# A change to a kernel

A Trainium2 kernel in raw Bass. Each change is traced through the code before it is run; then its result is given, and at the end why.

## The kernel

This version passes the check below. Parts that the changes do not touch are left out, as marked.

~~~python
from contextlib import ExitStack
import numpy as np
import concourse.bass as bass
from concourse import mybir
F32 = mybir.dt.float32
I32 = mybir.dt.int32
U32 = mybir.dt.uint32
ALU = mybir.AluOpType
ACT = mybir.ActivationFunctionType
AX = mybir.AxisListType
N, D = 3125, 256
P = 125
NT = N // P
GT = 5
NG = NT // GT
GN = GT * P
KC = D // 128
# ... lines 18 to 22 left out
NTE = -(-E // TE)
# ... lines 24 to 26 left out
GH = 4
HD = D // GH
GW = HD + 2
GD = GH * GW
IG = 4
BSTEPS = 7
# ... lines 33 to 46 left out
WEIGH, SUM, ADD = 10, 11, 12
AHEAD = 3
SLOPE = 0.2
LOW = -float(2 ** 100)
MH, MD = 8, 32
FF = 1024
# ... lines 53 to 59 stand in the diff
        self._nc, self._all = nc, {}
    def __getitem__(self, name):
        if name not in self._all:
            self._all[name] = self._nc.alloc_semaphore(name=name)
# ... lines 64 to 72 left out
def layer_norm(v, s, tag, n, src, dst, st, mv, ve, rstd):
    v.sem_inc(s[tag + "_seen"], 1)
    for j in range(GT):
        v.bn_stats(st[:, j, :], src(j)).then_inc(s[tag + "_stats"], 1)
    v.wait_ge(s[tag + "_stats"], GT * n + GT)
    v.sem_inc(s[tag + "_seen"], 1)
    for j in range(GT):
        v.bn_aggr(mv[:, j, :], st[:, j, :]).then_inc(s[tag + "_aggr"], 1)
    v.wait_ge(s[tag + "_aggr"], GT * n + GT)
    v.tensor_scalar(ve[:, :], mv[:, :, 1], EPS, None, ALU.add).then_inc(s[tag + "_vareps"], 1)
    v.wait_ge(s[tag + "_rstd"], n + 1)
    for j in range(GT):
        v.tensor_scalar(dst(j), src(j), mv[:, j, 0:1], rstd[:, j:j + 1],
                        ALU.subtract, ALU.mult).then_inc(s[tag + "_out"], 1)
def rstd_side(p, s, tag, n, ve, rstd, mhalf):
    p.wait_ge(s[tag + "_vareps"], n + 1)
    p.tensor_tensor(rstd[:, :], ve[:, :], mhalf[:, :], ALU.pow).then_inc(s[tag + "_rstd"], 1)
def all_stats(v, s, tag, src, st, mv, ve, ready=None):
    for t in range(NT):
        if ready and t % GT == 0:
            ready(t // GT)
        v.bn_stats(st[:, t, :], src(t)).then_inc(s[tag + "_stats"], 1)
    v.wait_ge(s[tag + "_stats"], NT)
    for t in range(NT):
        v.bn_aggr(mv[:, t, :], st[:, t, :]).then_inc(s[tag + "_aggr"], 1)
    v.wait_ge(s[tag + "_aggr"], NT)
    v.tensor_scalar(ve[:, :], mv[:, :, 1], EPS, None, ALU.add).then_inc(s[tag + "_vareps"], 1)
    v.wait_ge(s[tag + "_rstd"], 1)
def normalised(v, s, tag, g, src, dst, mv, rstd):
    for t in range(g * GT, (g + 1) * GT):
        v.tensor_scalar(dst(t), src(t), mv[:, t, 0:1], rstd[:, t:t + 1], ALU.subtract, ALU.mult).then_inc(s[tag + "_out"], 1)
def row(x, g, j):
    return x[:, g * GT + j, :] if isinstance(g, int) else x[:, bass.ds(g * GT + j, 1), :].rearrange("p a d -> p (a d)")
def picked(a, l):
    if isinstance(l, int):
        return a[l]
    return a[bass.ds(l, 1)].rearrange("a b c -> (a b) c" if len(a.shape) == 3 else "a b -> (a b)")
def mixer(nc, s, XS, ident, w, xg_d, x, xn_d, sums_d, xx_d):
    with ExitStack() as c:
        def sb(name, shape, dt=F32):
            return c.enter_context(nc.sbuf_tensor(name, shape, dt))
# ... lines 114 to 126 stand in the diff
        w2 = sb("m_w2", [128, FC, D])
        ln1 = sb("m_ln1", [128, 2, KC])
        ln2 = sb("m_ln2", [128, 2, KC])
        b1 = sb("m_b1", [128, FC])
        bias = sb("m_bias", [P, 2, D])
        ones = sb("m_ones", [128, 128])
        st = sb("m_st", [P, GT, 6])
        mv = sb("m_mv", [P, GT, 2])
# ... lines 135 to 154 stand in the diff
        pH = ps("m_pH", [128, 4, 512])
        pO0 = ps("m_pO0", [128, 512])
# ... lines 157 to 170 stand in the diff
            def load_attn(l):
                for i, name in enumerate(("Wq", "Wk", "Wv")):
                    sp.dma_start(wqkv[:, :, i * D:(i + 1) * D], chunked(picked(w[name], l))).then_inc(s["m_attn_w"], 16)
                sp.dma_start(wo[:, :, :], chunked(picked(w["Wo"], l))).then_inc(s["m_attn_w"], 16)
                sp.dma_start(ln1[:, 0, :], picked(w["ln1_g"], l)).then_inc(s["m_attn_w"], 16)
                sp.dma_start(ln1[:, 1, :], picked(w["ln1_b"], l)).then_inc(s["m_attn_w"], 16)
# ... lines 177 to 186 left out
            with sp.Fori(0, DEPTH - 1) as l:
                sp.wait_ge(s["m_o_out"], PER_O * l + OUT_ATTN(NG - 2) + GT + 2)
                load_attn(l + 1)
                sp.wait_ge(s["m_o_out"], PER_O * l + PER_O + 2)
                load_ff(l + 1)
        @block.gpsimd
        def _(p):
            p.memset(mhalf[:, :], -0.5).then_inc(s["m_const"], 1)
            p.memset(ones[:, :], 1.0).then_inc(s["m_const"], 1)
# ... lines 196 to 202 stand in the diff
            def parts_of(g):
                rows = slice(g * GN, (g + 1) * GN) if isinstance(g, int) else bass.ds(g * GN, GN)
                for n, a in enumerate((x, xn_d, sums_d)):
                    p.dma_start(parts[:, n, :, :], a[rows, :].rearrange("(t p) d -> p t d", p=P)).then_inc(s["m_parts"], 16)
            def summed(g, n):
                p.wait_ge(s["m_parts"], 48 * n + 48)
                p.sem_inc(s["m_seen"], 1)
                p.tensor_tensor(parts[:, 0, :, :], parts[:, 0, :, :], parts[:, 1, :, :], ALU.add).then_inc(s["m_sum"], 1)
                p.wait_ge(s["m_sum"], 2 * n + 1)
                p.tensor_tensor(parts[:, 0, :, :], parts[:, 0, :, :], parts[:, 2, :, :], ALU.add).then_inc(s["m_sum"], 1)
                p.wait_ge(s["m_sum"], 2 * n + 2)
# ... lines 214 to 233 stand in the diff
        @block.tensor
        def _(pe):
            def cols(g, j):
                return slice((g * GT + j) * P, (g * GT + j + 1) * P) if isinstance(g, int) else bass.ds((g * GT + j) * P, P)
            def transposes(n, src, ready, count, outs):
                pe.wait_ge(s[ready], count)
                pe.wait_ge(s["m_t_out"], n + 1)
                pe.wait_ge(s["m_o_out"], outs + 2)
                for k in range(KC):
# ... lines 243 to 273 stand in the diff
                    o = pO[(j + parity) % 2][0:P, :]
                    if (j + parity) % 2:
                        pe.wait_ge(s["m_t_out"], t_out + 1)
                    pe.wait_ge(s["m_o_out"], PER_O * l + base + j + 1)
# ... lines 278 to 280 left out
            def attn_out(l, g, base, parity):
                t_out = PER_T * l + FILL_Q[4] + 1 if g < 2 else T2(l, g - 1) + 1
                out_rows(l, base, parity, lambda k, j: HT[:, k, cols(g, j)], MO, KC, t_out)
            def mlp_out(l, g, base, parity):
                pe.wait_ge(s["m_gelu"], FC * (NG * l + g) + FC + 2)
                out_rows(l, base, parity, lambda k, j: HID[:, k, j * P:(j + 1) * P], w2, FC,
                         T2(l, min(g + 1, NG - 1)) + 1)
            def hidden(l, g):
                pe.wait_ge(s["m_t_out"], T2(l, g) + 2)
                for f in range(FC):
                    b = 2 * (f % 2)
                    pe.wait_ge(s["m_gelu"], FC * (NG * l + g) + f + 1)
                    for h, (at, n) in enumerate(HALVES):
                        for k in range(KC):
                            ins = pe.matmul(pH[:, b + h, 0:n], w1[:, k, f * 128:(f + 1) * 128], H2[:, k, at:at + n],
                                            start=(k == 0), stop=(k == KC - 1))
                    ins.then_inc(s["m_hid"], 1)
            pe.wait_ge(s["m_const"], 3)
# ... lines 299 to 331 stand in the diff
                for m in range(KC):
                    pe.wait_ge(s["m_o_out"], PER_O * l + m + 1)
                    pe.matmul(pO[m], CT[:, m, :], wo[:, m, :], start=True, stop=True).then_inc(s["m_o_full"], 1)
# ... lines 335 to 365 stand in the diff
                    for f in range(FC):
                        b = 2 * (f % 2)
                        a.wait_ge(s["m_hid"], FC * (NG * l + g) + f + 1)
                        for h, (at, n) in enumerate(HALVES):
                            ins = a.activation(HID[:, f, at:at + n], pH[:, b + h, 0:n], ACT.Gelu, bias=b1[:, f:f + 1])
                        ins.then_inc(s["m_gelu"], 1)
        @block.vector
        def _(v):
            def norm(n, src, dst):
                layer_norm(v, s, "m_ln", n, src, dst, st, mv, ve, rstd)
            def out_transposed(n, dst, ln=None):
                v.wait_ge(s["m_t_full"], n + 1)
                for k in range(KC):
                    o = dst(k).rearrange("p (j q) -> p j q", j=GT)
                    i = pT[:, GT * k:GT * k + GT, 0:P]
                    if ln is None:
                        ins = v.tensor_copy(o, i)
                    else:
                        ins = v.tensor_scalar(o, i, ln[:, 0, k:k + 1], ln[:, 1, k:k + 1], ALU.mult, ALU.add)
# ... lines 385 to 417 stand in the diff
                v.wait_ge(s["m_biased"], 2 * NG * l + n + 1)
                v.sem_inc(s["m_bias_seen"], 1)
                for j in range(GT):
                    v.wait_ge(s["m_o_full"], PER_O * l + base + j + 1)
                    x = row(XS, g, j)
                    v.tensor_tensor(x, x, pO[(j + parity) % 2][0:P, :], ALU.add).then_inc(s["m_o_out"], 1)
# ... lines 424 to 479 stand in the diff
                    v.tensor_scalar(MO[:, m, :], pO[m], rk[:, m:m + 1], None, ALU.mult).then_inc(s["m_o_out"], 1)
# ... lines 481 to 496 stand in the diff
                with v.Fori(1, NG - 1) as g:
# ... lines 498 to 504 stand in the diff
    with ExitStack() as keep:
        def kept(name, shape, dt=F32):
            return keep.enter_context(nc.sbuf_tensor(name, shape, dt))
# ... lines 508 to 512 left out
        with ExitStack() as c:
# ... lines 514 to 520 left out
            st = c.enter_context(nc.sbuf_tensor("p_st", [P, NT, 6], F32))
            mv = c.enter_context(nc.sbuf_tensor("p_mv", [P, NT, 2], F32))
            ve = c.enter_context(nc.sbuf_tensor("p_ve", [P, NT], F32))
            rstd = c.enter_context(nc.sbuf_tensor("p_rstd", [P, NT], F32))
            mhalf = c.enter_context(nc.sbuf_tensor("p_mhalf", [P, NT], F32))
            pT = c.enter_context(nc.psum_tensor("p_pT", [128, 12, 128], F32))
            pP = c.enter_context(nc.psum_tensor("p_pP", [128, 2, 2, 512], F32))
            def sb(name, shape, dt=F32):
                return c.enter_context(nc.sbuf_tensor(name, shape, dt))
# ... lines 530 to 568 left out
            def _(sp):
                sp.dma_start(ends_i[:, 0, :], g["dstT"][0:1, 0:NTE].broadcast_to([NW, NTE])).then_inc(s["i_ends"], 16)
                sp.dma_start(ends_i[:, 1, :], g["dstT"][TE - 1:TE, 0:NTE].broadcast_to([NW, NTE])).then_inc(s["i_ends"], 16)
                for q in range(2):
                    sp.dma_start(XS[:, q * GT:(q + 1) * GT, :], x[q * GN:(q + 1) * GN, :].rearrange("(t p) d -> p t d", p=P)).then_inc(s[f"p_x{q}"], 16)
# ... lines 574 to 591 left out
                sp.dma_start(xn_d.rearrange("(t p) d -> p t d", p=P), XS[:, :, :]).then_inc(s["p_stored"], 16)
# ... lines 593 to 620 left out
            def _(a):
                for q in range(2, NG):
                    a.dma_start(XS[:, q * GT:(q + 1) * GT, :], x[q * GN:(q + 1) * GN, :].rearrange("(t p) d -> p t d", p=P)).then_inc(s[f"p_x{q}"], 16)
# ... lines 624 to 631 left out
            def _(p):
                p.memset(mhalf[:, :], -0.5).then_inc(s["p_const"], 1)
# ... lines 634 to 645 left out
                for k in range(CH):
                    at = bass.IndirectOffsetOnAxis(ap=tile_i[:, k:k + 1], axis=0)
                    p.indirect_dma_start(out=dst_i[:, k, :], out_offset=None, in_=g["dst"], in_offset=at).then_inc(s["i_dst"], 16)
                    p.indirect_dma_start(out=src_i[:, k, :], out_offset=None, in_=g["src"], in_offset=at).then_inc(s["i_src"], 16)
                    if k == 4:
                        rstd_side(p, s, "p_ln", 0, ve, rstd, mhalf)
                for k in range(CH):
                    at = bass.IndirectOffsetOnAxis(ap=tile_i[:, k:k + 1], axis=0)
# ... lines 654 to 658 left out
            def _(pe):
# ... lines 660 to 662 left out
                pe.matmul(pN[:, NW:2 * NW], wide[:, 0, :], ident[0:NW, 0:NW], start=True, stop=True)
                pe.matmul(pN[:, 2 * NW:3 * NW], wide[:, 1, :], ident[0:NW, 0:NW], start=True, stop=True).then_inc(s["i_tab"], 1)
                for q in range(NG):
# ... lines 666 to 668 left out
                    for k in range(KC):
                        for j in range(GT):
                            ins = pe.transpose(pT[:, GT * k + j, 0:P], XS[:, GT * q + j, k * 128:(k + 1) * 128], ident[0:P, 0:P])
# ... lines 672 to 675 left out
                for w in range(NW):
# ... lines 677 to 684 left out
                    if 0 <= n < 2 * CH:
# ... lines 686 to 689 left out
                        pe.transpose(pX[n % 2], t[:, n % CH, :], ident[:, :]).then_inc(s["i_x"], 1)
                pe.wait_ge(s["i_any"], 2)
                pe.transpose(pN[0:2 * CH, 0:128], anyb[:, :, :].rearrange("p n c -> p (n c)"), ident[:, :]).then_inc(s["i_any_turned"], 1)
            @block.vector
            def _(v):
# ... lines 695 to 705 left out
                then(v.tensor_reduce(counts[:, :], below[:, :, :], AX.X, ALU.add))
                then(v.tensor_tensor(nitems[:, :], counts[:, 0:1], counts[:, 1:2], ALU.subtract))
                then(v.tensor_scalar(evens[:, :], evens[:, :], nitems[:, 0:1], 2.0, ALU.is_lt, ALU.mult))
                then(v.tensor_reduce(nitems[:, :], evens[:, :], AX.X, ALU.add))
                v.tensor_scalar(wide[:, 0, :], one28[:, :], nitems[:, 0:1], None, ALU.mult).then_inc(s["i_wide"], 1)
                v.tensor_scalar(wide[:, 1, :], one28[:, :], counts[:, 1:2], None, ALU.mult).then_inc(s["i_wide"], 1)
# ... lines 712 to 733 left out
                for t in range(NT):
                    if t % GT == 0:
                        v.wait_ge(s[f"p_x{t // GT}"], 16)
                    v.bn_stats(st[:, t, :], XS[:, t, :]).then_inc(s["p_ln_stats"], 1)
                v.wait_ge(s["p_ln_stats"], NT)
                for t in range(NT):
                    v.bn_aggr(mv[:, t, :], st[:, t, :]).then_inc(s["p_ln_aggr"], 1)
                v.wait_ge(s["p_ln_aggr"], NT)
                v.tensor_scalar(ve[:, :], mv[:, :, 1], EPS, None, ALU.add).then_inc(s["p_ln_vareps"], 1)
# ... lines 743 to 763 left out
                v.tensor_tensor(dl[:, :, :], dst_f[:, :, :], base[:, :].unsqueeze(2).broadcast_to([128, CH, TE]), ALU.subtract).then_inc(s["i_dl"], 1)
                v.wait_ge(s["p_linear"], 1)
                half = by_head(attx[:, :])
                beside = (ok[:, 1, :, :], dst_f[:, :, :])
                def between(w):
# ... lines 769 to 775 left out
                    elif w == 3:
                        v.wait_ge(s["i_inside"], 2)
                        v.tensor_tensor(ok[:, 0, :, :], ok[:, 0, :, :], ok[:, 1, :, :], ALU.mult).then_inc(s["i_inside"], 1)
                    elif w == 4:
                        v.wait_ge(s["i_inside"], 3)
                        v.wait_ge(s["i_next"], 1)
                        v.tensor_tensor(ok[:, 0, :, :], ok[:, 0, :, :], dst_f[:, :, :], ALU.mult).then_inc(s["i_key"], 1)
# ... lines 783 to 799 left out
                    elif FLAGS + 2 <= w < FLAGS + 4:
                        n = w - FLAGS - 2
                        v.wait_ge(s["i_unlike"], n + 1)
                        v.tensor_scalar(beside[n], beside[n], LOW, None, ALU.mult).then_inc(s["i_breaks"], 1)
# ... lines 804 to 819 left out
        with ExitStack() as mid:
            ACC = mid.enter_context(nc.sbuf_tensor("g_acc", [WN, NW, MW], F32))
            with ExitStack() as c:
                def sb(name, shape, dt=F32):
                    return c.enter_context(nc.sbuf_tensor(name, shape, dt))
# ... lines 825 to 842 left out
                OH = sb("b_oh", [TE, 2, IG, WN])
# ... lines 844 to 946 left out
                def _(pe):
                    def slot(i, base, t):
# ... lines 949 to 1009 left out
                        elif tau == 4:
                            pe.wait_ge(s["c_fade"], n)
                            row = OH[0:1, (t - SUM) % 2, 0, :]
# ... lines 1013 to 1018 left out
                def _(a):
                    def slot(i, base, t):
# ... lines 1021 to 1030 left out
                        if exists(base, t, -WEIGH):
                            ts = (t - WEIGH) % RING
                            of, m = PCX[:, ts // BSTEPS, :, :, :], M[:, t % 2, :, :]
                            first = IG * (ts % BSTEPS)
# ... lines 1035 to 1150 left out
            with ExitStack() as c:
                def sb(name, shape, dt=F32):
                    return c.enter_context(nc.sbuf_tensor(name, shape, dt))
# ... lines 1154 to 1159 left out
                S = sb("e_s", [WN, NW, D])
# ... lines 1161 to 1232 left out
                def _(v):
# ... lines 1234 to 1273 left out
                    for n in range(2):
                        at = slice(n * HALF, (n + 1) * HALF)
                        half = S[:, at, :]
                        hd = half.rearrange("p w (h d) -> p w h d", h=GH)
                        summed = ACC[:, at, 0:GD].rearrange("p w (h d) -> p w h d", h=GH)[:, :, :, 0:HD]
# ... lines 1279 to 1285 left out
BS = 256
# ... lines 1287 to 1290 left out
def experts(nc, s, XS, ident, w, out, xg_d, y_d, xx_d):
    with ExitStack() as c:
        def sb(name, shape, dt=F32):
            return c.enter_context(nc.sbuf_tensor(name, shape, dt))
        def ps(name, shape):
            return c.enter_context(nc.psum_tensor(name, shape, F32))
        HT = sb("f_ht", [128, KC, N])
# ... lines 1298 to 1303 left out
        HID = sb("f_hid", [128, 2, FC, BS])
# ... lines 1305 to 1310 left out
        ones = sb("f_ones", [P, P])
        st = sb("f_st", [P, NT, 6])
        mv = sb("f_mv", [P, NT, 2])
        ve = sb("f_ve", [P, NT])
        rstd = sb("f_rstd", [P, NT])
        mhalf = sb("f_mhalf", [P, NT])
# ... lines 1317 to 1335 left out
        before = sb("f_before", [P, BLOCKS, EXPERTS])
# ... lines 1337 to 1341 left out
        pH = ps("f_pH", [128, 4, 512])
# ... lines 1343 to 1359 left out
        def _(sp):
# ... lines 1361 to 1373 left out
            for g in range(NG):
                tiles, nodes = slice(g * GT, (g + 1) * GT), slice(g * GN, (g + 1) * GN)
# ... lines 1376 to 1554 left out
        def _(v):
# ... lines 1556 to 1563 left out
            def whole(g):
                tiles = XS[:, g * GT:(g + 1) * GT, :]
# ... lines 1566 to 1682 left out
def gps_layer(nc, a, out):
    with ExitStack() as c:
        zone = c.enter_context(nc.sbuf_tensor("XS", [128, NT * D], F32))
        XS = zone[0:P, :].rearrange("p (t d) -> p t d", d=D)
        ident = c.enter_context(nc.sbuf_tensor("ident", [128, 128], F32))
# ... lines 1688 to 1712 left out
def laid_out(inputs):
    a = {n: np.asarray(v) for n, v in inputs.items()}
    tiles = NTE + 1
# ... lines 1716 to 1745 left out
~~~

## The check

Each version is built for the chip and then run in the instruction-level simulator with its race detector on. The run must end, and the outputs must be finite and agree with the reference within bounds. A version can fail by a data race, a semaphore race, a deadlock, NaN or inf, wrong values, a read of memory that it has not written, or a refusal by the build. The simulator fills memory that was never written with NaN and refuses most reads of bytes that still belong to an earlier tile.

## Change 1, to the kernel above

~~~diff
--- before.py
+++ after.py
@@ -53,7 +53,6 @@
 FC = FF // 128
 QK_SCALE = float(MD) ** -0.25
 EPS = 1e-5
-LOWEST = -3.0e38
 CONSTS = 2
 class Names:
     def __init__(self, nc):
@@ -114,13 +113,13 @@
         def ps(name, shape):
             return c.enter_context(nc.psum_tensor(name, shape, F32))
         KK = sb("m_kk", [P, NT, D])
-        VV = sb("m_vv", [P, NT, D])
+        KE = sb("m_ke", [P, NT, D])
         HT = sb("m_ht", [128, KC, N])
         H2 = sb("m_h2", [128, KC, GN])
         N2 = sb("m_n2", [P, GT, D])
         HID = sb("m_hid", [128, FC, GN])
         QE = sb("m_qe", [P, 2, GT, D])
-        QN = sb("m_qn", [P, GT, D])
+        QH = HID[0:P, :, :].rearrange("p f n -> p (f n)")[:, 0:3 * GT * D].rearrange("p (g j d) -> p g j d", g=3, d=D)
         wqkv = sb("m_wqkv", [128, KC, 3 * D])
         wo = sb("m_wo", [128, KC, D])
         w1 = sb("m_w1", [128, KC, FF])
@@ -135,20 +134,23 @@
         ve = sb("m_ve", [P, GT])
         rstd = sb("m_rstd", [P, GT])
         mhalf = sb("m_mhalf", [P, NT])
-        st0 = sb("m_st0", [P, NT, 6])
-        mv0 = sb("m_mv0", [P, NT, 2])
-        ve0 = sb("m_ve0", [P, NT])
-        rstd0 = sb("m_rstd0", [P, NT])
+        st0 = sb("m_st0", [P, NG - 1, GT, 6])
+        mv0 = sb("m_mv0", [P, NG - 1, GT, 2])
+        ve0 = sb("m_ve0", [P, NG - 1, GT])
+        rstd0 = sb("m_rstd0", [P, NG - 1, GT])
         zero = sb("m_zero", [128, D])
         parts = sb("m_parts", [P, 3, GT, D])
-        qmax = sb("m_qmax", [P, GT, MH])
+        qmax = sb("m_qmax", [P, GT * MH])
         qsum = sb("m_qsum", [P, GT * MH])
-        qrec = sb("m_qrec", [P, GT * MH])
+        qrec = sb("m_qrec", [P, NG, GT * MH])
         KM = sb("m_kmax", [P, D])
-        KG = sb("m_kgroup", [P, D])
+        KG = sb("m_kgroup", [P, 2, D])
         KS = sb("m_ksum", [P, GT, D])
+        KX = KS
         kcol = sb("m_kcol", [128, KC])
         kdiag = sb("m_kdiag", [128, KC, 128])
+        KH = sb("m_kh", [128, KC, D])
+        KB = sb("m_kb", [128, KC, D])
         CT = sb("m_ct", [128, KC, 128])
         rk = sb("m_rk", [128, KC])
         MO = sb("m_mo", [128, KC, D])
@@ -157,14 +159,21 @@
         pT = ps("m_pT", [128, 12, 128])
         pO = (pO0[:, 0:D], pT[:, 10:12, :].rearrange("p a b -> p (a b)"))
         block = c.enter_context(nc.Block())
+        def queries(g):
+            return QE[:, g, :, :] if g < 2 else QH[:, g - 2, :, :]
+        def by_heads(a):
+            return a.rearrange("p j (h d) -> p (j h) d", h=MH)
         PER_T, PER_O = 15, 52
-        FILL_Q = (4, 6, 7, 8, 9)
-        FILL_LN1 = (0, 1, 2, 3, 5)
+        FILL_LN1 = (0, 1, 2, 3, 4)
+        FILL_Q = (5, 6, 7, 8, 9)
+        LN1_DONE = (5, 15, 25, 35, 40)
+        TILES = 2 * NT
+        ROWS_OF = lambda u: (u + 2) % 4
         T2 = lambda l, g: PER_T * l + 10 + g
         OUT_FIRST, OUT_LAST = 2, 47
         OUT_ATTN = lambda g: 7 + 10 * g
         OUT_MLP = lambda g: 12 + 10 * g
-        KM_STEPS = NG + 1
+        KX_STEPS = NG + 2
         ATTN_DMAS, FF_DMAS = 7, 6
         @block.sync
         def _(sp):
@@ -196,7 +205,8 @@
             p.memset(CT[:, :, :], 0.0).then_inc(s["m_const"], 1)
             p.memset(zero[:, :], 0.0).then_inc(s["m_zero"], 1)
             p.wait_ge(s["m_const"], 3)
-            rstd_side(p, s, "m_ln0", 0, ve0, rstd0, mhalf)
+            for g in range(NG - 1):
+                rstd_side(p, s, "m_ln0", g, ve0[:, g, :], rstd0[:, g, :], mhalf[:, 0:GT])
             p.wait_ge(s["m_zero"], 1)
             p.dma_start(xg_d.rearrange("(c p) d -> p c d", p=128),
                         zero[:, :].unsqueeze(1).broadcast_to([128, xg_d.shape[0] // 128, D])).then_inc(s["m_zeroed"], 16)
@@ -214,20 +224,33 @@
                 p.sem_inc(s["m_seen"], 1)
                 rows = slice(g * GN, (g + 1) * GN) if isinstance(g, int) else bass.ds(g * GN, GN)
                 p.dma_start(xx_d[rows, :].rearrange("(t p) d -> p t d", p=P), parts[:, 0, :, :]).then_inc(s["m_xx"], 16)
-            parts_of(NG - 1)
-            summed(NG - 1, 0)
-            p.wait_ge(s["m_xx"], 16)
+            parts_of(0)
+            summed(0, 0)
             with p.Fori(0, DEPTH) as l:
+                rstd_side(p, s, "m_ln", 2 * NG * l, ve, rstd, mhalf[:, 0:GT])
                 p.wait_ge(s["m_xx"], 16 * l + 16)
                 p.sem_inc(s["m_seen"], 1)
-                parts_of(l)
-                summed(l, l + 1)
-                for g in range(1, NG):
+                parts_of(l + 1)
+                def q_norm(g):
+                    p.wait_ge(s["m_qrec"], NG * l + g + 1)
+                    q = by_heads(queries(g))
+                    p.tensor_tensor(q, q, qrec[:, g, :].unsqueeze(2).broadcast_to([P, GT * MH, MD]), ALU.mult).then_inc(s["m_qn"], 1)
+                def k_sum(g):
                     p.wait_ge(s["m_kexp"], NG * l + g + 1)
                     if g > 1:
                         p.wait_ge(s["m_ks"], (NG - 1) * l + g - 1)
-                    p.tensor_tensor(KS[:, :, :], KK[:, 0:GT, :] if g == 1 else KS[:, :, :], KK[:, g * GT:(g + 1) * GT, :], ALU.add).then_inc(s["m_ks"], 1)
-                with p.Fori(0, 2 * NG) as n:
+                    p.tensor_tensor(KS[:, :, :], KE[:, 0:GT, :] if g == 1 else KS[:, :, :], KE[:, g * GT:(g + 1) * GT, :], ALU.add).then_inc(s["m_ks"], 1)
+                q_norm(0)
+                k_sum(1)
+                q_norm(1)
+                k_sum(2)
+                summed(l + 1, l + 1)
+                q_norm(2)
+                k_sum(3)
+                q_norm(3)
+                k_sum(4)
+                q_norm(4)
+                with p.Fori(1, 2 * NG) as n:
                     rstd_side(p, s, "m_ln", 2 * NG * l + n, ve, rstd, mhalf[:, 0:GT])
             p.wait_ge(s["m_xx"], 16 * NG)
             p.wait_ge(s["m_zeroed"], 16)
@@ -243,31 +266,41 @@
                     for j in range(GT):
                         ins = pe.transpose(pT[:, GT * k + j, 0:P], src(j)[:, k * 128:(k + 1) * 128], ident[0:P, 0:P])
                 ins.then_inc(s["m_t_full"], 1)
-            def qkv(l, g, tiles):
+            def projected(l, n, g, tiles):
+                if n == 0:
+                    pe.wait_ge(s["m_t_out"], PER_T * l + FILL_LN1[g] + 2)
                 for j in tiles:
-                    t = NT * l + g * GT + j
-                    b = 2 * ((g * GT + j) % 2)
-                    pe.wait_ge(s["m_qkv_act"], t + (g == 0 and j == 0))
-                    pe.wait_ge(s["m_qkv_dve"], t + (g == 0 and j == 0))
+                    u = NT * n + g * GT + j
+                    if u >= 4:
+                        pe.wait_ge(s["m_kq_act"], TILES * l + u - 3)
                     for k in range(KC):
-                        pe.matmul(pH[0:P, b, 0:256], HT[:, k, cols(g, j)], wqkv[:, k, 0:256], start=(k == 0), stop=(k == KC - 1))
-                    for k in range(KC):
-                        ins = pe.matmul(pH[0:P, b + 1, 0:512], HT[:, k, cols(g, j)], wqkv[:, k, 256:768],
+                        ins = pe.matmul(pH[0:P, ROWS_OF(u), 0:D], HT[:, k, cols(g, j)], wqkv[:, k, (1 - n) * D:(2 - n) * D],
                                         start=(k == 0), stop=(k == KC - 1))
-                    ins.then_inc(s["m_qkv_full"], 1)
-            def context(l, g, first, last):
+                    ins.then_inc(s["m_kq_full"], 1)
+            def context(l, g, first, last, q_turned):
                 pe.wait_ge(s["m_kexp"], NG * l + g + 1)
                 for j in range(GT):
                     f, e = first and j == 0, last and j == GT - 1
-                    k_, v_ = row(KK, g, j), row(VV, g, j)
+                    n_, k_ = row(KK, g, j), row(KE, g, j)
+                    for m in range(KC):
+                        ins = pe.matmul(pH[:, m, 0:D], n_[:, m * 128:(m + 1) * 128], k_, start=f, stop=e)
+                if last:
+                    ins.then_inc(s["m_moment"], 1)
+                    pe.wait_ge(s["m_kq_act"], TILES * l + TILES)
+                    pe.wait_ge(s["m_ks"], (NG - 1) * l + NG - 1)
+                    for j in range(GT):
+                        ins = pe.matmul(pH[:, 2, 0:D], ones[0:P, :], KS[:, j, :], start=(j == 0), stop=(j == GT - 1))
+                    ins.then_inc(s["m_ksums"], 1)
+                    q_turned(NG - 1)
+                    for m in range(KC):
+                        for j in range(GT):
+                            pe.matmul(pO0[:, m:m + 1], KS[:, j, m * 128:(m + 1) * 128], ones[0:P, 0:1], start=(j == 0), stop=(j == GT - 1))
+                    pe.wait_ge(s["m_kh"], KC * l + KC)
                     for m in range(KC):
                         half = slice(m * 128, (m + 1) * 128)
-                        pe.matmul(pH[:, m, 0:128], v_[:, half], k_[:, half], start=f, stop=e)
-                if last:
-                    pe.wait_ge(s["m_ks"], (NG - 1) * l + NG - 1)
-                    for m in range(KC):
-                        for j in range(GT):
-                            ins = pe.matmul(pH[:, 2 + m, 0:1], KS[:, j, m * 128:(m + 1) * 128], ones[0:P, 0:1], start=(j == 0), stop=(j == GT - 1))
+                        for k in range(KC):
+                            ins = pe.matmul(pH[:, 3, half], wqkv[:, k, 512 + m * 128:512 + (m + 1) * 128], KH[:, k, half],
+                                            start=(k == 0), stop=(k == KC - 1))
                     ins.then_inc(s["m_ctx"], 1)
             def out_rows(l, base, parity, lhs, rhs, chunks, t_out):
                 for j in range(GT):
@@ -299,33 +332,52 @@
             with pe.Fori(0, DEPTH) as l:
                 pe.wait_ge(s["m_attn_w"], 16 * ATTN_DMAS * l + 16 * ATTN_DMAS)
                 def ln1_turned(g):
-                    transposes(PER_T * l + FILL_LN1[g], lambda j: row(KK, g, j), "m_ln_out", 50 * l + 25, PER_O * l)
+                    transposes(PER_T * l + FILL_LN1[g], lambda j: row(KK, g, j), "m_ln_out", 50 * l + LN1_DONE[g], PER_O * l)
                 def q_turned(g):
-                    transposes(PER_T * l + FILL_Q[g], lambda j: QN[:, j, :], "m_qn", NG * l + g + 1, PER_O * l)
+                    transposes(PER_T * l + FILL_Q[g], lambda j: queries(g)[:, j, :], "m_qn", NG * l + g + 1, PER_O * l)
+                def k_max_turned():
+                    pe.wait_ge(s["m_kmax"], l + 1)
+                    for k in range(KC):
+                        ins = pe.transpose(pO0[:, k * 128:k * 128 + P], KM[:, k * 128:(k + 1) * 128], ident[0:P, 0:P])
+                    ins.then_inc(s["m_kturned"], 1)
+                def k_max_rows():
+                    pe.wait_ge(s["m_kdiag"], KC * l + KC)
+                    for k in range(KC):
+                        ins = pe.matmul(pO0[0:P, 256 + k * 128:256 + (k + 1) * 128], ones[:, 0:P], kdiag[:, k, :], start=True, stop=True)
+                    ins.then_inc(s["m_kmax_rows"], 1)
                 ln1_turned(0)
                 ln1_turned(1)
-                for g in range(NG):
-                    qkv(l, g, (0, 1))
-                    if g + 2 < NG:
-                        ln1_turned(g + 2)
-                    qkv(l, g, (2, 3))
-                    if g:
-                        q_turned(g - 1)
-                    qkv(l, g, (4,))
-                pe.wait_ge(s["m_kmax"], KM_STEPS * l + NG + 1)
-                for k in range(KC):
-                    ins = pe.transpose(pO0[:, k * 128:k * 128 + P], KM[:, k * 128:(k + 1) * 128], ident[0:P, 0:P])
-                ins.then_inc(s["m_kturned"], 1)
-                pe.wait_ge(s["m_kdiag"], KC * l + KC)
-                for k in range(KC):
-                    ins = pe.matmul(pO0[0:P, 256 + k * 128:256 + (k + 1) * 128], ones[:, 0:P], kdiag[:, k, :], start=True, stop=True)
-                ins.then_inc(s["m_kmax_rows"], 1)
-                pe.wait_ge(s["m_qkv_act"], NT * l + NT + 1)
-                pe.wait_ge(s["m_qkv_dve"], NT * l + NT + 1)
-                for g in range(NG):
-                    if g == NG - 1:
-                        q_turned(4)
-                    context(l, g, g == 0, g == NG - 1)
+                projected(l, 0, 0, (0, 1))
+                ln1_turned(2)
+                projected(l, 0, 0, (2, 3, 4))
+                projected(l, 0, 1, (0, 1))
+                ln1_turned(3)
+                projected(l, 0, 1, (2, 3, 4))
+                projected(l, 0, 2, (0, 1))
+                ln1_turned(4)
+                projected(l, 0, 2, (2, 3, 4))
+                projected(l, 0, 3, range(GT))
+                projected(l, 0, 4, range(GT))
+                projected(l, 1, 0, (0, 1, 2, 3))
+                k_max_turned()
+                projected(l, 1, 0, (4,))
+                projected(l, 1, 1, (0,))
+                k_max_rows()
+                projected(l, 1, 1, (1, 2, 3, 4))
+                projected(l, 1, 2, range(GT))
+                projected(l, 1, 3, (0, 1, 2))
+                q_turned(0)
+                projected(l, 1, 3, (3, 4))
+                projected(l, 1, 4, range(GT))
+                q_turned(1)
+                pe.wait_ge(s["m_kq_act"], TILES * l + TILES - 2)
+                context(l, 0, True, False, q_turned)
+                context(l, 1, False, False, q_turned)
+                q_turned(2)
+                context(l, 2, False, False, q_turned)
+                context(l, 3, False, False, q_turned)
+                q_turned(3)
+                context(l, 4, False, True, q_turned)
                 pe.wait_ge(s["m_ct"], 8 * l + 8)
                 pe.wait_ge(s["m_t_out"], PER_T * l + FILL_Q[4] + 2)
                 pe.wait_ge(s["m_ksub"], NG * l + NG)
@@ -335,31 +387,54 @@
                 pe.wait_ge(s["m_o_out"], PER_O * l + 4)
                 attn_out(l, 0, OUT_FIRST, 0)
                 attn_out(l, 1, OUT_ATTN(0), 1)
-                transposes(T2(l, 0), lambda j: N2[:, j, :], "m_ln_out", 50 * l + 30, PER_O * l + OUT_ATTN(0) + GT)
+                transposes(T2(l, 0), lambda j: N2[:, j, :], "m_ln_out", 50 * l + 45, PER_O * l + OUT_ATTN(0) + GT)
                 pe.wait_ge(s["m_ff_w"], 16 * FF_DMAS * l + 16 * FF_DMAS)
                 for g in range(NG - 1):
                     if g:
                         attn_out(l, g + 1, OUT_ATTN(g), 1)
                     hidden(l, g)
-                    transposes(T2(l, g + 1), lambda j: N2[:, j, :], "m_ln_out", 50 * l + 10 * g + 35, PER_O * l + OUT_ATTN(g) + GT)
+                    transposes(T2(l, g + 1), lambda j: N2[:, j, :], "m_ln_out", 50 * l + 10 * g + 50, PER_O * l + OUT_ATTN(g) + GT)
                     mlp_out(l, g, OUT_MLP(g), 0)
                 hidden(l, NG - 1)
                 mlp_out(l, NG - 1, OUT_LAST, 1)
         @block.scalar
         def _(a):
             with a.Fori(0, DEPTH) as l:
+                def rows_out(n, g, tiles):
+                    for j in tiles:
+                        u = NT * n + g * GT + j
+                        a.wait_ge(s["m_kq_full"], TILES * l + u + 1)
+                        a.activation(queries(g)[:, j, :] if n else row(KE, g, j), pH[0:P, ROWS_OF(u), 0:D], ACT.Copy).then_inc(s["m_kq_act"], 1)
+                def q_exp(g):
+                    a.wait_ge(s["m_qless"], NG * l + g + 1)
+                    a.activation(queries(g), queries(g), ACT.Exp, scale=QK_SCALE).then_inc(s["m_qexp"], 1)
+                def k_exp(g):
+                    a.wait_ge(s["m_ksub"], NG * l + g + 1)
+                    kg = KE[:, g * GT:(g + 1) * GT, :]
+                    a.activation(kg, kg, ACT.Exp, scale=QK_SCALE).then_inc(s["m_kexp"], 1)
                 for g in range(NG):
-                    for j in range(GT):
-                        b = 2 * ((g * GT + j) % 2)
-                        a.wait_ge(s["m_qkv_full"], NT * l + g * GT + j + 1)
-                        a.activation(row(KK, g, j), pH[0:P, b + 1, 0:256], ACT.Copy)
-                        a.activation(row(VV, g, j), pH[0:P, b + 1, 256:512], ACT.Copy).then_inc(s["m_qkv_act"], 1)
-                    a.wait_ge(s["m_qkv_dve"], NT * l + g * GT + GT + 1)
-                    a.activation(QE[:, g % 2, :, :], QE[:, g % 2, :, :], ACT.Exp, scale=QK_SCALE).then_inc(s["m_qexp"], 1)
-                with a.Fori(0, NG) as g:
-                    a.wait_ge(s["m_ksub"], NG * l + g + 1)
-                    kg = KK[:, bass.ds(g * GT, GT), :]
-                    a.activation(kg, kg, ACT.Exp, scale=QK_SCALE).then_inc(s["m_kexp"], 1)
+                    rows_out(0, g, range(GT))
+                rows_out(1, 0, range(GT))
+                rows_out(1, 1, (0, 1, 2, 3))
+                q_exp(0)
+                rows_out(1, 1, (4,))
+                k_exp(0)
+                rows_out(1, 2, (0, 1))
+                k_exp(1)
+                rows_out(1, 2, (2, 3))
+                q_exp(1)
+                rows_out(1, 2, (4,))
+                rows_out(1, 3, (0, 1, 2))
+                k_exp(2)
+                rows_out(1, 3, (3,))
+                q_exp(2)
+                rows_out(1, 3, (4,))
+                rows_out(1, 4, (0, 1, 2))
+                k_exp(3)
+                rows_out(1, 4, (3, 4))
+                q_exp(3)
+                k_exp(4)
+                q_exp(4)
                 a.wait_ge(s["m_ff_w"], 16 * FF_DMAS * l + 16 * FF_DMAS)
                 with a.Fori(0, NG) as g:
                     a.wait_ge(s["m_o_full"], PER_O * l + 10 * g + 7)
@@ -385,33 +460,37 @@
                 ins.then_inc(s["m_t_out"], 1)
             def group_cols(g):
                 return lambda k: HT[:, k, g * GN:(g + 1) * GN] if isinstance(g, int) else HT[:, k, bass.ds(g * GN, GN)]
-            def q_tile(l, g, j):
-                t = NT * l + g * GT + j
-                b = 2 * ((g * GT + j) % 2)
-                v.wait_ge(s["m_qkv_full"], t + 1)
-                q = pH[0:P, b, 0:256].rearrange("p (h d) -> p h d", h=MH)
-                v.tensor_reduce(qmax[:, j, :], q, AX.X, ALU.max).then_inc(s["m_qmax"], 1)
-                v.wait_ge(s["m_qmax"], t + 1)
-                v.tensor_tensor(QE[:, g % 2, j, :].rearrange("p (h d) -> p h d", h=MH), q,
-                                qmax[:, j, :].unsqueeze(2).broadcast_to([P, MH, MD]), ALU.subtract).then_inc(s["m_qkv_dve"], 1)
+            def q_less(l, g):
+                v.wait_ge(s["m_kq_act"], TILES * l + NT + g * GT + GT)
+                v.tensor_reduce(qmax[:, :], by_heads(queries(g)), AX.X, ALU.max).then_inc(s["m_qmax"], 1)
+                v.wait_ge(s["m_qmax"], NG * l + g + 1)
+                v.tensor_tensor(by_heads(queries(g)), by_heads(queries(g)), qmax[:, :].unsqueeze(2).broadcast_to([P, GT * MH, MD]),
+                                ALU.subtract).then_inc(s["m_qless"], 1)
             def k_max(l, g):
-                v.wait_ge(s["m_qkv_act"], NT * l + g * GT + GT + 1)
-                kg = KK[:, g * GT:(g + 1) * GT, :] if isinstance(g, int) else KK[:, bass.ds(g * GT, GT), :]
-                v.tensor_reduce(KG[:, :], kg.rearrange("p j d -> p d j"), AX.X, ALU.max).then_inc(s["m_kgroup"], 1)
-                v.wait_ge(s["m_kgroup"], NG * l + g + 1)
-                v.wait_ge(s["m_kmax"], KM_STEPS * l + g + 1)
-                v.tensor_tensor(KM[:, :], KM[:, :], KG[:, :], ALU.max).then_inc(s["m_kmax"], 1)
-            def q_exp(g):
-                return QE[:, g % 2, :, :].rearrange("p j (h d) -> p (j h) d", h=MH)
+                v.wait_ge(s["m_kq_act"], TILES * l + g * GT + GT)
+                if g > 1:
+                    v.wait_ge(s["m_kx"], KX_STEPS * l + g - 1)
+                v.tensor_tensor(KX[:, :, :], KE[:, 0:GT, :] if g == 1 else KX[:, :, :], KE[:, g * GT:(g + 1) * GT, :], ALU.max).then_inc(s["m_kx"], 1)
+            def k_max_folded(l, n):
+                v.wait_ge(s["m_kx"], KX_STEPS * l + NG - 2 + n)
+                a, b = ((KX[:, 0:2, :], KX[:, 2:4, :]), (KX[:, 0, :], KX[:, 1, :]), (KX[:, 0, :], KX[:, 4, :]))[n]
+                v.tensor_tensor(a, a, b, ALU.max).then_inc(s["m_kx"], 1)
+            def k_max_last(l):
+                v.wait_ge(s["m_kq_act"], TILES * l + NT)
+                last = KE[:, (NG - 1) * GT:, :]
+                v.tensor_tensor(KG[:, :, :], last[:, 0:2, :], last[:, 2:4, :], ALU.max).then_inc(s["m_kgroup"], 1)
+                v.wait_ge(s["m_kx"], KX_STEPS * l + NG + 1)
+                v.tensor_tensor(KX[:, 0, :], KX[:, 0, :], last[:, 4, :], ALU.max).then_inc(s["m_kx"], 1)
+                v.wait_ge(s["m_kgroup"], 2 * l + 1)
+                v.tensor_tensor(KG[:, 0, :], KG[:, 0, :], KG[:, 1, :], ALU.max).then_inc(s["m_kgroup"], 1)
+                v.wait_ge(s["m_kgroup"], 2 * l + 2)
+                v.wait_ge(s["m_kx"], KX_STEPS * l + KX_STEPS)
+                v.tensor_tensor(KM[:, :], KX[:, 0, :], KG[:, 0, :], ALU.max).then_inc(s["m_kmax"], 1)
             def q_sum(l, g):
                 v.wait_ge(s["m_qexp"], NG * l + g + 1)
-                v.tensor_reduce(qsum[:, :], q_exp(g), AX.X, ALU.add).then_inc(s["m_qsum"], 1)
+                v.tensor_reduce(qsum[:, :], by_heads(queries(g)), AX.X, ALU.add).then_inc(s["m_qsum"], 1)
                 v.wait_ge(s["m_qsum"], NG * l + g + 1)
-                v.reciprocal(qrec[:, :], qsum[:, :]).then_inc(s["m_qrec"], 1)
-            def q_norm(l, g):
-                v.wait_ge(s["m_qrec"], NG * l + g + 1)
-                v.tensor_tensor(QN[:, :, :].rearrange("p j (h d) -> p (j h) d", h=MH), q_exp(g),
-                                qrec[:, :].unsqueeze(2).broadcast_to([P, GT * MH, MD]), ALU.mult).then_inc(s["m_qn"], 1)
+                v.reciprocal(qrec[:, g, :], qsum[:, :]).then_inc(s["m_qrec"], 1)
             def add_rows(l, g, base, parity, which, n):
                 x = XS[:, g * GT:(g + 1) * GT, :] if isinstance(g, int) else XS[:, bass.ds(g * GT, GT), :]
                 v.tensor_tensor(x, x, bias[:, which, :].unsqueeze(1).broadcast_to([P, GT, D]), ALU.add).then_inc(s["m_biased"], 1)
@@ -424,56 +503,93 @@
             def norm_after(l, g, n, base, dst):
                 v.wait_ge(s["m_o_out"], PER_O * l + base + GT + 2)
                 norm(n, lambda j: row(XS, g, j), dst)
-            for name, k in (("m_t_out", 1), ("m_o_out", 2), ("m_gelu", 2), ("m_qkv_act", 1), ("m_qkv_dve", 1)):
+            for name, k in (("m_t_out", 1), ("m_o_out", 2), ("m_gelu", 2)):
                 v.sem_inc(s[name], k)
-            all_stats(v, s, "m_ln0", lambda t: XS[:, t, :], st0, mv0, ve0)
-            for g in range(NG):
-                normalised(v, s, "m_ln0", g, lambda t: XS[:, t, :], lambda t: KK[:, t, :], mv0, rstd0)
-            v.wait_ge(s["m_ln0_out"], NT)
-            v.sem_inc(s["m_ln_out"], NT)
+            def first_stats(g):
+                for j in range(GT):
+                    v.bn_stats(st0[:, g, j, :], XS[:, g * GT + j, :]).then_inc(s["m_ln0_stats"], 1)
+                v.wait_ge(s["m_ln0_stats"], GT * g + GT)
+                for j in range(GT):
+                    v.bn_aggr(mv0[:, g, j, :], st0[:, g, j, :]).then_inc(s["m_ln0_aggr"], 1)
+                v.wait_ge(s["m_ln0_aggr"], GT * g + GT)
+                v.tensor_scalar(ve0[:, g, :], mv0[:, g, :, 1], EPS, None, ALU.add).then_inc(s["m_ln0_vareps"], 1)
+            def first_norm(g):
+                v.wait_ge(s["m_ln0_rstd"], g + 1)
+                if g:
+                    v.sem_inc(s["m_ln_out"], GT)
+                for j in range(GT):
+                    v.tensor_scalar(row(KK, g, j), XS[:, g * GT + j, :], mv0[:, g, j, 0:1], rstd0[:, g, j:j + 1],
+                                    ALU.subtract, ALU.mult).then_inc(s["m_ln_out"], 1)
+            first_stats(0)
+            for g in range(1, NG - 1):
+                first_stats(g)
+                first_norm(g - 1)
+            first_norm(NG - 2)
             with v.Fori(0, DEPTH) as l:
                 v.wait_ge(s["m_attn_w"], 16 * ATTN_DMAS * l + 16 * ATTN_DMAS)
-                v.memset(KM[:, :], LOWEST).then_inc(s["m_kmax"], 1)
-                out_transposed(PER_T * l + FILL_LN1[0], group_cols(0), ln1)
-                out_transposed(PER_T * l + FILL_LN1[1], group_cols(1), ln1)
-                for g in range(NG):
-                    q_tile(l, g, 0)
-                    if g:
-                        k_max(l, g - 1)
-                    q_tile(l, g, 1)
-                    if g:
-                        q_sum(l, g - 1)
-                    if g + 2 < NG:
-                        out_transposed(PER_T * l + FILL_LN1[g + 2], group_cols(g + 2), ln1)
-                    q_tile(l, g, 2)
-                    if g:
-                        q_norm(l, g - 1)
-                    q_tile(l, g, 3)
-                    if g:
-                        out_transposed(PER_T * l + FILL_Q[g - 1], group_cols(g - 1))
-                    q_tile(l, g, 4)
-                k_max(l, 4)
+                def ln1_out(g):
+                    out_transposed(PER_T * l + FILL_LN1[g], group_cols(g), ln1)
+                def q_out(g):
+                    out_transposed(PER_T * l + FILL_Q[g], group_cols(g))
+                def k_less(g):
+                    if g == 0:
+                        v.wait_ge(s["m_kmax_rows"], l + 1)
+                        v.sem_inc(s["m_k_seen"], 1)
+                    kg = KE[:, g * GT:(g + 1) * GT, :]
+                    v.tensor_tensor(kg, kg, pO0[0:P, 256:512].unsqueeze(1).broadcast_to([P, GT, D]), ALU.subtract).then_inc(s["m_ksub"], 1)
+                ln1_out(0)
+                ln1_out(1)
+                v.wait_ge(s["m_o_out"], PER_O * l + 2)
+                norm(2 * NG * l, lambda j: row(XS, NG - 1, j), lambda j: row(KK, NG - 1, j))
+                ln1_out(2)
+                ln1_out(3)
+                k_max(l, 1)
+                ln1_out(4)
+                k_max(l, 2)
+                k_max(l, 3)
+                for n in range(3):
+                    k_max_folded(l, n)
+                k_max_last(l)
                 v.wait_ge(s["m_kturned"], l + 1)
                 v.tensor_reduce(kcol[:, :], pO0[:, 0:D].rearrange("p (k n) -> p k n", k=KC)[:, :, 0:P], AX.X, ALU.max).then_inc(s["m_kcol"], 1)
                 v.wait_ge(s["m_kcol"], l + 1)
                 for k in range(KC):
                     v.tensor_scalar(kdiag[:, k, :], ident[:, :], kcol[:, k:k + 1], None, ALU.mult).then_inc(s["m_kdiag"], 1)
-                v.wait_ge(s["m_kmax_rows"], l + 1)
-                v.wait_ge(s["m_qkv_act"], NT * l + NT + 1)
+                q_less(l, 0)
+                k_less(0)
+                k_less(1)
+                q_less(l, 1)
+                q_sum(l, 0)
+                k_less(2)
+                q_less(l, 2)
+                q_sum(l, 1)
+                k_less(3)
+                q_out(0)
+                q_less(l, 3)
+                q_sum(l, 2)
+                k_less(4)
+                q_out(1)
+                q_less(l, 4)
+                q_sum(l, 3)
+                q_out(2)
+                q_sum(l, 4)
+                q_out(3)
+                q_out(4)
+                v.wait_ge(s["m_ksums"], l + 1)
+                for k in range(KC):
+                    v.tensor_scalar(KB[:, k, :], pH[:, 2, 0:D], ln1[:, 1, k:k + 1], None, ALU.mult).then_inc(s["m_kb"], 1)
+                v.wait_ge(s["m_moment"], l + 1)
+                v.wait_ge(s["m_kb"], KC * l + KC)
                 v.sem_inc(s["m_k_seen"], 1)
-                kmax_rows = pO0[0:P, 256:512].unsqueeze(1).broadcast_to([P, GT, D])
-                with v.Fori(0, NG) as g:
-                    kg = KK[:, bass.ds(g * GT, GT), :]
-                    v.tensor_tensor(kg, kg, kmax_rows, ALU.subtract).then_inc(s["m_ksub"], 1)
-                q_sum(l, 4)
-                q_norm(l, 4)
-                out_transposed(PER_T * l + FILL_Q[4], group_cols(4))
+                for k in range(KC):
+                    v.scalar_tensor_tensor(out=KH[:, k, :], in0=pH[:, k, 0:D], scalar=ln1[:, 0, k:k + 1], in1=KB[:, k, :],
+                                           op0=ALU.mult, op1=ALU.add).then_inc(s["m_kh"], 1)
                 v.wait_ge(s["m_ctx"], l + 1)
-                v.reciprocal(rk[:, :], pH[:, 2:4, 0]).then_inc(s["m_rk"], 1)
+                v.reciprocal(rk[:, :], pO0[:, 0:KC]).then_inc(s["m_rk"], 1)
                 for m in range(KC):
                     for b in range(4):
                         r = slice(32 * b, 32 * b + 32)
-                        v.tensor_copy(CT[r, m, 32 * b:32 * b + 32], pH[r, m, 32 * b:32 * b + 32]).then_inc(s["m_ct"], 1)
+                        v.tensor_copy(CT[r, m, 32 * b:32 * b + 32], pH[r, 3, m * 128 + 32 * b:m * 128 + 32 * b + 32]).then_inc(s["m_ct"], 1)
                 v.wait_ge(s["m_rk"], l + 1)
                 for m in range(KC):
                     v.wait_ge(s["m_o_full"], PER_O * l + m + 1)
@@ -481,16 +597,16 @@
                 v.wait_ge(s["m_ff_w"], 16 * FF_DMAS * l + 16 * FF_DMAS)
                 to_n2, to_h2 = (lambda j: N2[:, j, :]), (lambda k: H2[:, k, :])
                 add_rows(l, 0, OUT_FIRST, 0, 0, 0)
-                norm_after(l, 0, 10 * l, OUT_FIRST, to_n2)
+                norm_after(l, 0, 10 * l + 1, OUT_FIRST, to_n2)
                 add_rows(l, 1, OUT_ATTN(0), 1, 0, 1)
                 out_transposed(T2(l, 0), to_h2, ln2)
                 def ln1_after(g):
-                    norm_after(l, g, 10 * l + 2 * g + 2, OUT_MLP(g), lambda j: row(KK, g, j))
+                    norm_after(l, g, 10 * l + 2 * g + 3, OUT_MLP(g), lambda j: row(KK, g, j))
                 def ff_group(g, first):
                     if not first:
                         add_rows(l, g + 1, OUT_ATTN(g), 1, 0, 2 * g + 1)
                         ln1_after(g - 1)
-                    norm_after(l, g + 1, 10 * l + 2 * g + 1, OUT_ATTN(g), to_n2)
+                    norm_after(l, g + 1, 10 * l + 2 * g + 2, OUT_ATTN(g), to_n2)
                     out_transposed(T2(l, g + 1), to_h2, ln2)
                     add_rows(l, g, OUT_MLP(g), 0, 1, 2 * g + 2)
                 ff_group(0, True)
@@ -498,7 +614,6 @@
                     ff_group(g, False)
                 ln1_after(NG - 2)
                 add_rows(l, NG - 1, OUT_LAST, 1, 1, 2 * NG - 1)
-                norm_after(l, NG - 1, 10 * l + 9, OUT_LAST, lambda j: row(KK, NG - 1, j))
 def graph_attention(nc, s, zone, XS, ident, x, xn_d, g, sums_d, scratch):
     key_d, dl_d, eat_d, ea_d, xl_d, wl_d, breaks_d, any_d = (scratch[n] for n in ("key", "dl", "eat", "ea", "xl", "wl", "breaks", "any"))
     by_head = lambda a: a.rearrange("p (h d) -> p h d", h=GH)
~~~

### Trace

1. The hunks, in order.
 - `LOWEST` goes. `VV` becomes `KE`; `QN` becomes `QH`, a view of `HID`.
 - `st0`, `mv0`, `ve0`, `rstd0` are per group; `qmax` is flat, `qrec` has NG slots, `KG` has two; `KX = KS`; `KH` and `KB` are added.
 - New constants: `FILL_*`, `LN1_DONE`, `TILES = 50`, `ROWS_OF`, `KX_STEPS = 7`.
 - gpsimd: four `rstd_side` calls, `parts_of(0)`, then q_norm and k_sum per layer.
 - tensor: `projected` uses pH banks 0-3; `context` accumulates n^T k, then ksums in bank 2, key sums in pO0, and wqkv-times-KH in bank 3.
 - scalar: `rows_out`, `q_exp`, `k_exp`.
 - vector: the chain is rewritten and the last group's norm moves to the next layer's start.

2. Space. Per partition, `KE` replaces `VV` at equal size. `QN` (5·256·4 = 5120 B) goes. `KG` adds 1024, `KH` and `KB` add 2048 each, `qrec` adds 640; `st0`, `mv0` and the others shrink. Net growth is about +640-ish minus shrinkage of (5·6+5·2+5+5)·4 = 200, so near 440 B. `QH` needs 3·5·256 = 3840 elements of `HID`'s FC·GN = 8·625 = 5000. It fits.

3. ROWS_OF(u) = (u+2)%4. The guard for u≥4 waits `m_kq_act` ≥ 50l+u−3, which is completion of tile u−4, the bank's previous user. For u=0..3 there is no explicit wait. In layer 0 the banks are pre-owned by nobody in this block. In layer l≥1, who last used pH? `hidden(l-1, 4)` used all four banks, read by ACT Gelu. PE then waits in `mlp_out(NG-1)` for `m_gelu` ≥ 8(5l+4)+10, all gelus of the layer (initial 2). So it is closed. Vector's CT copy of bank 3 precedes `m_ct`, waited by PE.

4. `projected` with n=0 uses wqkv columns (1−0)·256..512, the K columns; n=1 uses 0..256, Q. `wqkv[:, k, 512+...]` is V. K writes `KE`, Q writes `queries(g)`. HT for group g must be ln1 output: `FILL_LN1[g]+2` equals t_out after fill g (initial 1, each fill +1, so fill n done means n+2). Closed. For n=1 the same HT group holds ln1 until `q_out(g)` overwrites it. `q_out(0)` writes HT group 0 after `q_turned(0)`, which PE issues after `projected(1,3,(0,1,2))`. `m_t_full` comes from a later transpose, and matmuls complete in program order, as the Trainium skill states, so group 0's reads are done. q_out(1) likewise.

5. pT and pO[1]. `transposes(n)` waits `m_t_out` ≥ PER_T·l+n+1 and `m_o_out` ≥ 52l+2. pT slots 0-9 fill 2.5 banks; pO[1] is slots 10-11 in bank 2. All fills are in sequence: PE order is ln1 0,1,2,3,4, then q 0,1,2,3,4, matching vector's ln1_out and q_out order. Good.

6. ln1 counts. `m_ln_out` per layer is 50: 25 ln1 plus 25 N2. The initial pre-loop gives groups 0-3: `first_norm(0)` no sem_inc, +5 → 5; g=1..3 each add 5 by sem_inc and 5 → 15, 25, 35. `norm(2·NG·l)` then gives +5 → 40. `LN1_DONE` = (5,15,25,35,40) matches. Within `layer_norm`, is there `v.sem_inc(s[tag+"_seen"])` only; `m_ln_out` rises by 5 per norm. Per layer norms: 1 (group 4), then N2(0) → 45, `first`: N2(1) → 50, `50l+10g+50` with g=0 → 50. Then in ff_group(1): ln1_after(0) → 55, N2(2) → 60 = 10·1+50. g=3: 80. ln1_after(3) → 85. Next layer wants 50(l+1)+5 = 55 for group 0 (done at 55), group 1 65: ln1_after(1) follows N2(2)=60, so 65. Group 3: 85 = 50+35. Group 4: 90. Closed. T2 fills 10..14 follow.

7. Norm indices. `norm(n)` waits `m_ln_stats` ≥ 5n+5: n = 10l (start), 10l+1, 10l+2, ff_group(1): ln1_after(0) is 3, N2 is 4; g=3: 2·2+3 = 7, 8; `ln1_after(3)` is 9. Ten in all. gpsimd: n=10l at loop top, then Fori 1..9. Matched.

8. Deadlock on gpsimd. At the top p waits `m_ln_vareps` 10l+1; vector issues it after `m_o_out` ≥ 52l+2, and ln1_out(0), ln1_out(1), which need PE transposes 0 and 1, with no dependency on gpsimd work behind this wait. For l=0, `summed(0,0)` before it depends only on DMA. Then `m_xx` ≥ 16l+16: `summed(l,l)` sent it. `parts_of(l+1)`: for l=DEPTH−1 this requires NG−1 ≥ DEPTH. The tail waits `m_xx` ≥ 16·NG = 80, so DEPTH+1 = NG stores, DEPTH = 4 as before (old: NG−1 plus 0..DEPTH−1). `m_parts` count 48(n+1) agrees.

9. gpsimd order q0,k1,q1,k2,summed,q2,k3,q3,k4,q4. q_norm(0) needs `m_qrec`≥1: vector q_sum(0) needs q_exp(0). ACT: q_exp(0) after rows_out(1,1,0..3); needs q_less(0). Vector q_less(0) waits `m_kq_act` 25+5, before which kmax steps need k_max_turned, issued after projected(1,0,0..3). PE u=28 needs kq_act 26: ACT gets there. `k_max_rows` after u=30, waits kdiag: fine. ACT at q_exp(0) has completed u≤33; PE then can run to u=37 freely. k_exp(0) needs k_less(0), after `m_kmax_rows`. q_exp(1) is after u=38; q_less(1) needs 25+10=35, given by rows_out(1,1,4). Good. q_exp(2) after u=43; q_less(2) needs 40: done. q_sum(0) precedes k_less(2); ACT k_exp(2) sits after u=42. k_less(3) then q_out(0) needs q_turned(0), PE after u=42 with `m_qn`: gpsimd q_norm(0) fine. q_exp(2) needs q_less(2), before q_out(0): fine. q_less(3) waits 45: u=44 is rows_out(1,3,(4,)), which PE issues after q_turned(0). q_turned(0) waits `m_t_out`, FILL 5 → 6 = ln1_4 done. Fine. q_sum(2) needs q_exp(2), fine. q_out(1) needs PE after u=49, which needs kq_act 46; ACT order reaches u=47 after q_exp(2) only; then k_exp(3) needs k_less(3), already done. Fine. q_less(4) waits 50: fine. q_sum(3): q_exp(3) needs q_less(3): done; then k_exp(4) needs k_less(4): done. q_out(2) needs q_norm(2): gpsimd k_sum(2) needs k_exp(2), done; k_sum reads fine. q_out(3): q_turned(3) after context 3. q_out(4): q_turned(4) in context last, after `m_ksums`, which needs `m_ks` 4 = k_sum(4), needing k_exp(4). Fine. No cycle appears.

10. KX shares KS. k_sum(1) writes KS after `m_kexp` 2; k_max's KX reads end at `m_kmax`, before k_less. The chain kmax → transposes → ksub → kexp orders it. Next layer's KX write at k_max(l,1) follows PE key-sum reads via `m_ctx`. Closed.

11. pO0 conflicts. Key sums write columns 0-1 of the pO0 bank after q_turned(4), whose `m_qn` wait leads back through q_less(4), issued after k_less(4); yet vector k_less(4) reads pO0. Is it complete? `m_kexp` 5 waited by context(4) implies `m_ksub` 5. Closed. The start flag clears bits only, and the m groups run sequentially.

12. Bank 0/1 in `context(0)`: PE waits `m_kq_act` ≥ 48, completing u≤47. Banks for u=46,47,48,49: 0,1,2,3. So 0 and 1 are free, and 2, 3 wait for 50. Vector KB reads bank 2 after `m_ksums`; PE meanwhile writes pT and pO0, then waits `m_kh`. Bank 3 written afterward. Two open groups sit in banks 0 and 1 separately. Good.

13. Algebra. pH[m] = Σ n_[:,m]·k: rows are LN1 feature, columns key. KH = g·moment + b·ksum, matching Σ (g n+b) k. `ones[0:P,:]` times KS gives ksum on all rows. Then Wv^T KH gives rows v-feature, columns k-feature, as before. rk is per key feature; MO = pO·rk follows. KK must still hold n_ at context: overwritten only by ln1_after and, for group 4, by the norm at the next layer's start, both later. Group 4's KK norm reads XS after the previous layer's `add_rows(NG-1)`: wait 52l+2 counts it (OUT_LAST+GT = 52). Closed. The moved KK write of group 4 follows context's reads in the previous layer by `m_ctx`.

14. After the last layer, the removed final norm has no consumer printed. QH over HID: layer l+1's rows_out writes HID after PE's mlp_out reads; ACT waits `m_kq_full` from later PE matmuls. Gelu writes HID after `m_hid`, issued after PE read q_turned(4) and after vector's reads. ACT's own order and gpsimd's are behind `m_qn`. Closed.

15. Is the `qsum`/`qmax` reuse ordered? q_less(1) writes qmax after q_less(0)'s subtract; does a wait cover it? q_less(0)→k_less(0)→k_less(1)→q_less(1) waits only `m_kq_act`. The reuse is write-after-read on one in-order vector queue, and the old `qsum` and `KG` leaned on the same. The Trainium skill warns of read-after-write only; the DRAIN spaces starts. KB reuse is behind `m_kh`/`m_ctx`. k_max's RAW is waited by `m_kx`: g=2 waits 7l+1; folds wait 4,5,6; last waits 6 then 7. Fold n=0 waits NG−2 = 3? That is KX_STEPS·l+3+0 = 3, and k_max(1..3) gives 3. n=1: 4, n=2: 5, last: 6, then 7 increments total; `KX_STEPS` = 7. The "4,5,6" above is corrected to 3,4,5. Fold elements: max of 0,1 with 2,3, then 0 with 1, then 4. Complete.

16. Semaphore races. `m_ln_out`'s sem_inc is issued between batches: `first_norm(g)` adds GT by sem_inc as a sequencer step, possibly while group g−1's five writes are still in flight. Count then: with g−1=0 in flight, sem may hit 5 early from the sem_inc, while PE waits ≥5 for group 0. Does a line order it? `first_norm(1)` comes after `first_stats(2)`, which waits `m_ln0_stats` 15 and issues after `first_norm(0)`; its bn_stats increments come after the norm instructions on the strict FIFO. That closes groups 0→1 and 1→2 by completion of later instructions; `first_norm(3)` follows first_norm(2) directly, with only `m_ln0_rstd` ≥ 4 between. That value needs vareps of `first_stats(3)`, issued before first_norm(2). So group 2's five writes are not waited before `sem_inc(GT)`. PE waits for group 2 at 25: the sum reaches 15+5(sem_inc for g=2)+5 writes = 25. With the g=3 sem_inc, 20+5 = 25 can be met with no write of group 2 landed. That is a wait which different increments can meet.

17. Does anything else hold PE's `ln1_turned(2)`? It also waits `m_t_out` ≥ 3, that is out_transposed 1 done on vector, which is issued after `first_norm(3)`; those increments come from vector instructions after all the normalising. So in practice the ln1 writes precede. By that path `m_ln_out` is also already 40 or more before PE passes, if in-order completion is granted, and `m_t_out` is waited after `ready`. PE's wait on 25 itself can be met by the sem_inc early, but data access follows `m_t_out` ≥ 3. The data is therefore safe, whereas the counting question stays open for a detector of waits: the wait at 25 can be met by either set of increments. The old code separated its lump with `v.wait_ge(s["m_ln0_out"], NT)` before the `sem_inc`.

18. Weighing. Banks, counts, algebra and queue order close on the printed lines. The one place unclosed is the `sem_inc(s["m_ln_out"], GT)` in `first_norm(3)`, unordered by any wait against group 2's five increments of that semaphore, with PE's wait at 25 between. Whether it counts depends on vector increments being held apart from a sequencer's; a sequencer instruction does not wait for the engine's completion, as the Trainium skill says. The same gap for g=1,2 closes through the stats waits. The forecast leans to a pass, since the riskiest read is still held by `pe.wait_ge(s["m_t_out"], n + 1)`, with the semaphore race as the first rival.

Verdict before the run: it passes the check (chance of passing: 57 in 100).

### Result

The version failed with a data race.

~~~text
RaceCondition: Single-core race (core 0)
WRITE(m_qsum) without proper synchronization with prior op READ(m_qsum) which is DVE instruction #2266, but this WRITE is only synchronized with DVE instructions through #2265.
Prior Instruction I-8058 : DVE Reciprocal wait:S[m_qsum]>=R[DVE_tmp_8033] out=[dt.float32@m_qrec_set+120:[[200, 125], [1, 40]]] in=[dt.float32@m_qsum_set:[[40, 125], [1, 40]]]  update:S[m_qrec]++1
Current Instruction I-8065 : DVE TensorReduce wait:S[m_qexp]>=R[DVE_tmp_8051] out=[dt.float32@m_qsum_set:[[40, 125], [1, 40]]] in=[dt.float32@m_hid_set+2560:[[5000, 125], [32, 40], [1, 32]]] op=AluOpType.add axis=AxisListType.X  update:S[m_qsum]++1
~~~

## Trying a fix

The READ of `m_qsum` is `v.reciprocal(qrec[:, g, :], qsum[:, :])` with g = 3: offset 120 is slot 3 of 40. The WRITE is the reduce of `q_sum(l, 4)`: offset 2560 of HID is two groups of 1280, `queries(4)`. Vector is known complete only through #2265; the reciprocal is #2266. Earlier pairs have a `q_less` between them, whose `m_qmax` wait covers the reciprocal. Between `q_sum(l, 3)` and `q_sum(l, 4)` stands only `q_out(2)`, whose `m_t_full` wait rests on `m_qn` 3, and `m_qexp` 5 needs no later reciprocal. The rewritten vector order set this off; step 15's queue argument is insufficient. `q_sum` must wait for the previous `m_qrec`. The same missing completion wait stands before `sem_inc` in `first_norm(3)`, so each lump should wait for earlier `m_ln_out` increments.

~~~diff
--- before.py
+++ after.py
@@ -488,4 +488,6 @@
                 v.tensor_tensor(KM[:, :], KX[:, 0, :], KG[:, 0, :], ALU.max).then_inc(s["m_kmax"], 1)
             def q_sum(l, g):
+                if g:
+                    v.wait_ge(s["m_qrec"], NG * l + g)
                 v.wait_ge(s["m_qexp"], NG * l + g + 1)
                 v.tensor_reduce(qsum[:, :], by_heads(queries(g)), AX.X, ALU.add).then_inc(s["m_qsum"], 1)
@@ -517,4 +519,5 @@
                 v.wait_ge(s["m_ln0_rstd"], g + 1)
                 if g:
+                    v.wait_ge(s["m_ln_out"], 2 * GT * g - GT)
                     v.sem_inc(s["m_ln_out"], GT)
                 for j in range(GT):
~~~

After g groups `m_qrec` stands at `NG * l + g`, so each reduce now follows the previous reciprocal. `m_ln_out` is 5, 15 and 25 before the lumps of groups 1, 2 and 3, exactly `2 * GT * g - GT`. Both waits look back at vector's own issued work, so neither can deadlock, and no memory is added. The remaining risk is a second fault past `q_sum(4)`, in the new KB, KH and reciprocal chain; their printed waits recount cleanly. Chance of passing: 80 in 100.

The patched version passed the check.

The run confirms the `m_qrec` wait as a cure for `m_qsum`; nothing ran on a chip. It is needed only at g = 4. No hunk ran alone, so the `m_ln_out` wait is unproven. "Each lump should wait" overstates it: lumps 1 and 2 already follow stats waits, and before the wait for 25 `projected(l, 0, 0, (0, 1))` awaits `m_t_out` 2, which comes after `first_norm(3)`. The `m_ln_out` wait orders more than the data needs.

## Why change 1 failed

The deciding rule is the message's: between two compute instructions of VectorE too, a write after a read needs a wait or an explicit drain that proves the read complete; queue order alone does not count. Before the change, the vector `q_norm` waited for `m_qrec` at `NG * l + g + 1` between successive `q_sum` calls, the last pair included.

A chip would likely be unharmed (not run): the Trainium skill makes VectorE a strict FIFO and says that one intervening DVE op clears even the stale read-after-write, and the two copies of `q_out(2)` intervene.

The trace in hindsight. Step 15 went wrong. It asked about `qsum` reuse and closed it with "the old `qsum` and `KG` leaned on the same". The old vector `q_norm` held `v.wait_ge(s["m_qrec"], NG * l + g + 1)` between successive `q_sum` calls; the change moved that wait to gpsimd. Listing the removed block's waits, then the order `q_sum(l, 3)`, `q_out(2)`, `q_sum(l, 4)`, would have shown it. The old `KG` was covered as well: the `q_tile` calls between two `k_max` calls waited for `m_qmax`, which proved the read of `KG` complete. "The Trainium skill warns of read-after-write only" was taken as permission.

The same step said `q_less(1)` "waits only `m_kq_act`". That wait does cover `qmax`: 35 is reached by `rows_out(1, 1, (4,))`, after `q_exp(0)` waited for `m_qless`.

Step 16 feared that the wait for 25 could be met with no write of group 2 landed. Tensor reaches that wait only after `projected(l, 0, 0, (0, 1))` has waited for `m_t_out` 2, which follows `first_norm(3)` in vector's order. The failing run reported no race there, and the patched version adds a wait all the same. Step 17's count of 40 is wrong: only 35 is assured at `m_t_out` 3, since group 4's norm follows `ln1_out(1)`. Step 9 has a wrong count too: by the guard `TILES * l + u - 3`, u=28 needs `m_kq_act` 25, not 26; its conclusion stands. Step 18 is wrong that queue order closes and that the `sem_inc` in `first_norm(3)` is the one place unclosed: the last reuse of `qsum` was open, and that `sem_inc` was closed by `m_t_out` 2.

To carry over. When a change moves an operation to another engine, list the waits it made on the old engine and check every reused scratch buffer there pair by pair, the last pair included, for a wait that covers the previous read.
